# A change to a kernel

A Trainium2 kernel in raw Bass. Each change is traced through the code before it is run; then its result is given, and at the end why.

## The inputs

From the reference program:

~~~python
kernel_name = 'mk_adj_preln_d4_adj_r2_86c03c'
~~~

The reference program's inputs, by name, type and shape:

~~~text
x: float32 [4096, 64]
adj: float32 [4096, 4096]
L0_gnn_t: float32 [1]
L1_gnn_weight: float32 [64, 64]
L2_gnn_W: float32 [64, 64]
L2_gnn_b: float32 [64]
L3_gnn_W_gat: float32 [64, 64]
L3_gnn_a_gat: float32 [128, 1]
L3_gnn_w_ih_e: float32 [192, 128]
L3_gnn_w_hh_e: float32 [192, 64]
L3_gnn_b_ih_e: float32 [192]
L3_gnn_b_hh_e: float32 [192]
L3_gnn_w_ih_n: float32 [192, 64]
L3_gnn_w_hh_n: float32 [192, 64]
L3_gnn_b_ih_n: float32 [192]
L3_gnn_b_hh_n: float32 [192]
~~~

## The kernel

This version passes the check below. Parts that the changes do not touch are left out, as marked.

~~~python
from contextlib import ExitStack
import numpy as np
import concourse.bass as bass
from concourse import mybir
F32 = mybir.dt.float32
F32R = mybir.dt.float32r
BF16 = mybir.dt.bfloat16
ALU = mybir.AluOpType
ACT = mybir.ActivationFunctionType
AX_X = mybir.AxisListType.X
P = 128
EPS = 1e-5
F_CONST, B_CONST, R_CONST = 1.0, 0.1, 0.01
ALPHA = 0.2
NEG_INF = -9000000000000000.0
ABSENT = -3.0e38
def gnn_stack(nc, x, adj, bd1, w2s, b2, wgat_t2, a2, wih_n_t, b_in, we1, we2, haug, out):
    N, D = x.shape
    RT = N // P
    IT = 4
    BLK = IT * P
    NB = N // BLK
    NQ = 4
    QC = N // NQ
    NT = N // P
    NS = NT // 2
    SQ = NS // NQ
    G3 = 3 * D
    EV = G3 + 2
    GT = 4
    NG = NT // GT
    NSLOT = 4
    turned_dram = nc.dram_tensor("turned_adj", (NB, NG, P, GT * BLK), F32, kind="Internal").ap()
    turned_chunks = turned_dram.rearrange("b (q g) p n -> b q p g n", q=NQ)
    adj_blocks = adj.rearrange("(b t p) j -> b p t j", t=IT, p=P)
    x_rows = x.rearrange("(t p) d -> p t d", p=P)
    out_rows = out.rearrange("(b t p) d -> b p t d", t=IT, p=P)
    with ExitStack() as ctx:
        def sb(name, shape, dt=F32):
            return ctx.enter_context(nc.sbuf_tensor(name, shape, dt))
        def sem(name):
            return ctx.enter_context(nc.semaphore(name))
        PS = ctx.enter_context(nc.psum_tensor("PS", [P, 8, 512], F32))
        TURN, ACC_A, ACC_P, ACC_M, ACC_N, TAIL, TAIL2 = 0, 2, 3, 4, 5, 6, 7
        G4 = PS[:, 4:8, :]
        U4 = PS[:, 0:2, 0:2 * G3].rearrange("p b (h g) -> p b h g", h=2)
        G1, U1 = PS[:, 6:7, :], PS[:, 0, :]
        WIDE = 1
        nat = sb("nat", [P, NQ, IT, QC])
        chunk = nat[:].rearrange("p q t (k n) -> p q (t k) n", n=BLK)
        spill = sb("spill", [P, NSLOT * GT * BLK])
        groups = spill[:].rearrange("p (g k n) -> p g k n", g=NSLOT, k=GT)
        H3T = spill[0:D, 0:N]
# ... lines 54 to 57 left out
        X = sb("X", [P, RT, D])
        H_buf = sb("H_buf", [P, RT * 2 * D])
        H01 = H_buf[:].rearrange("p (t d) -> p t d", t=RT)
        H3 = H_buf[:, 0:RT * D].rearrange("p (t d) -> p t d", t=RT)
        RH, PN, NN, OO = (H_buf[:, RT * D + k * 2 * IT * D:RT * D + (k + 1) * 2 * IT * D]
                          .rearrange("p (k t d) -> p k t d", k=2, t=IT) for k in range(4))
        H2 = sb("H2", [P, RT, D])
        H3HL = sb("H3HL", [P, RT, 2 * D], F32R)
# ... lines 66 to 71 left out
        b2_sb = sb("b2_sb", [P, D])
# ... lines 73 to 83 left out
        LG = 8
        xc = sb("xc", [P, LG, D])
        sq = sb("sq", [P, LG, D])
        st = sb("st", [P, 5, LG])
        hrow = sb("hrow", [P, IT, D])
        wrow = sb("wrow", [P, IT, D])
# ... lines 90 to 100 left out
        V = sb("V", [P, IT, 3])
        E = sb("E", [P, IT, 3])
        sm = sb("sm", [P, 4, IT])
        row_term = sb("row_term", [P, 2, IT])
        pr = sb("pr", [P, IT, 2])
        T1 = sb("T1", [P, IT, G3])
        TH = sb("TH", [P, 2, IT, 2 * D])
# ... lines 108 to 110 left out
        nat_loaded = [sem(f"nat_loaded{i}") for i in range(NQ)]
# ... lines 112 to 115 left out
        turned = sem("turned")
        spilled = [sem(f"spilled{i}") for i in range(NSLOT)]
        step_used = sem("step_used")
        even_out = sem("even_out")
        odd_out = sem("odd_out")
        signs_done = sem("signs_done")
        above_done = sem("above_done")
# ... lines 123 to 127 left out
        var_ready = sem("var_ready")
        std_ready = sem("std_ready")
        h_ready = sem("h_ready")
        tail_ready = sem("tail_ready")
        rows_ready = sem("rows_ready")
        hT_made = sem("hT_made")
        hT_saved = sem("hT_saved")
# ... lines 135 to 150 left out
        block = ctx.enter_context(nc.Block())
        def over_blocks(eng, body, last_apart):
            body(0, True, False)
            with eng.Fori(1, NB - 1 if last_apart else NB) as b:
                body(b, False, False)
            if last_apart:
                body(NB - 1, False, True)
        def either_way(eng, pass3):
            eng.wait_ge(any_below_ready, 1)
            some = eng.value_load(any_below[0:1, 0:1], min_val=0, max_val=1)
            with eng.If(some != 0):
                pass3(True)
            with eng.Else():
                pass3(False)
        def sums_saved(b, below):
            return 2 * NB + b * (4 if below else 2)
        def group_free(eng, b, g):
            if not (isinstance(b, int) and b == 0 and g < NSLOT):
                eng.wait_ge(spilled[g % NSLOT], 16 * (b * (NG // NSLOT) + g // NSLOT))
        def all_spilled(eng):
            for k in range(NSLOT):
                eng.wait_ge(spilled[k], 16 * (NG // NSLOT) * NB)
        @block.sync
        def _(sp):
            for g in range(RT // LG):
                sp.dma_start(X[:, g * LG:(g + 1) * LG, :], x_rows[:, g * LG:(g + 1) * LG, :]).then_inc(x_loaded[g], 16)
            sp.dma_start(bd1_sb[:], bd1).then_inc(bd1_loaded, 16)
            def load_adj(b, q):
                sp.dma_start(nat[:, q, :, :], adj_blocks[b, :, :, q * QC:(q + 1) * QC]).then_inc(nat_loaded[q], 16)
            def spill_group(b, g):
                sp.wait_ge(even_out, b * NS + (g + 1) * GT // 2)
                sp.wait_ge(odd_out, b * NS + (g + 1) * GT // 2)
                sp.dma_start(turned_dram[b, g], spill[:, (g % NSLOT) * GT * BLK:(g % NSLOT + 1) * GT * BLK])\
                  .then_inc(spilled[g % NSLOT], 16)
            def load_turned(b, q):
                sp.dma_start(chunk[:, q, :, :].rearrange("p (g k) n -> p g (k n)", k=GT),
                             turned_chunks[b, q]).then_inc(nat_loaded[q], 16)
            for q in range(NQ):
                load_adj(0, q)
            with sp.Fori(1, NB) as b:
                for q in range(NQ):
                    spill_group(b - 1, 2 * q)
                    spill_group(b - 1, 2 * q + 1)
                    sp.wait_ge(turned, (b - 1) * NT + (q + 1) * 2 * SQ + 4)
                    load_adj(b, q)
            for g in range(NG):
                spill_group(NB - 1, g)
            for k in range(NSLOT):
                sp.wait_ge(spilled[k], 16 * (NG // NSLOT) * (NB - 1))
            sp.wait_ge(turned, NB * NT)
            sp.wait_ge(signs_done, NB * NQ * IT)
            sp.wait_ge(above_done, NB * NQ * IT)
            for q in range(NQ):
                load_turned(0, q)
            all_spilled(sp)
            for p in (1, 2):
                if p == 2:
                    for q in range(NQ):
                        sp.wait_ge(step_used, (NB - 1) * NS + (q + 1) * SQ)
                        load_turned(0, q)
                with sp.Fori(1, NB) as b:
                    for q in range(NQ):
                        sp.wait_ge(step_used, ((p - 1) * NB + b - 1) * NS + (q + 1) * SQ)
                        load_turned(b, q)
        @block.gpsimd
        def _(pool):
            nc.gpsimd.memset(ident[:], 0.0)
            pool.drain()
            nc.gpsimd.affine_select(out=ident[:], in_=ident[:], compare_op=ALU.not_equal, fill=1.0, base=0,
                                    pattern=[[-1, P]], channel_multiplier=1).then_inc(ident_made, 1)
            with nc.allow_non_contiguous_dma(reason="the diagonal"):
                loads = [(w2s_sb, w2s), (wg_sb, wgat_t2), (a2_sb, a2), (wn_sb, wih_n_t),
                         (we1_sb, we1), (we2_sb, we2), (haug_sb, haug),
                         (b2_sb, b2.to_broadcast([P, D])), (b_in_sb, b_in.to_broadcast([P, D]))]
                for dst, src in loads:
                    pool.dma_start(dst[:, 0:src.shape[1]], src).then_inc(w_loaded, 16)
                diag = bass.AP(tensor=adj.tensor, offset=adj.offset, ap=[[N + 1, P], [P * (N + 1), RT], [1, 1]])
                pool.dma_start(dN[:].rearrange("p (t o) -> p t o", o=1), diag).then_inc(w_loaded, 16)
            with pool.Fori(0, NB) as b:
                pool.wait_ge(out_ready, b * IT + IT)
                pool.dma_start(out_rows[b], X[:, bass.ds(b * IT, IT), :]).then_inc(stored, 16)
            pool.wait_ge(stored, 16 * NB)
        N_LOADS = 10
        @block.tensor
        def _(pe):
            def turn(b, s):
                if s % SQ == 0:
                    pe.wait_ge(nat_loaded[(s // SQ) % NQ], 16 * (b + s // NS + 1))
                for c in (2 * s, 2 * s + 1):
                    q, k = (c // (2 * SQ)) % NQ, c % (2 * SQ)
                    for it in range(IT):
                        ins = pe.transpose(PS[:, TURN + c % 2, it * P:(it + 1) * P],
                                           nat[:, q, it, k * P:(k + 1) * P], ident[:])
                    ins.then_inc(turned, 1)
            def products(p, b, s, below):
                cs = (2 * s, 2 * s + 1)
                for c in cs:
                    A = groups[:, (c // GT) % NSLOT, c % GT, :] if p == 0 else chunk[:, c // (2 * SQ), c % (2 * SQ), :]
                    if p == 0:
                        ins = pe.matmul(PS[:, ACC_A, :], H01[:, c, :], A, start=c == 0, stop=c == NT - 1)
                    else:
                        half = slice(D * (c % 2), D * (c % 2) + D)
                        ins = pe.matmul(PS[half, ACC_A, :], (H2, H3)[p - 1][:, c, :], A, start=c < 2, stop=c >= NT - 2)
                if p == 2:
                    if s == NS - 1:
                        ins.then_inc(sums_a, 1)
                    for c in cs if below else ():
                        half = slice(D * (c % 2), D * (c % 2) + D)
                        pe.matmul(PS[half, ACC_N, :], H3[:, c, :], low[:, c % 4, :], start=c < 2, stop=c >= NT - 2)
                    if s == 0 and not (isinstance(b, int) and b == 0):
                        pe.wait_ge(acc_saved, sums_saved(b, below))
                    for c in cs:
                        ins = pe.matmul(PS[:, ACC_P, :], H3HL[:, c, :], pos[:, c % 8, :], start=c == 0, stop=c == NT - 1)
                    for c in cs if below else ():
                        ins = pe.matmul(PS[:, ACC_M, :], H3HL[:, c, :], neg[:, c % 4, :], start=c == 0, stop=c == NT - 1)
                if p > 0:
                    ins.then_inc(step_used, 1)
                elif s == NS - 1:
                    ins.then_inc(acc_full, 1)
            def tail12(p, b):
                pe.wait_ge(acc_saved, p * NB + b + 1)
                for it in range(IT):
                    rows = saved[:, 0, it * P:(it + 1) * P]
                    w, n = ((bd1_sb, 2 * D), (w2s_sb, D))[p]
                    ins = pe.matmul(PS[:, TAIL, it * n:(it + 1) * n], rows, w[:], start=True, stop=True)
                ins.then_inc(tail_ready, 1)
            def turn_h3(b):
                for it in range(IT):
                    ins = pe.transpose(PS[0:D, TAIL2, it * P:(it + 1) * P], hrow[:, it, :], ident[:])
                ins.then_inc(hT_made, 1)
            def tail3(b, it, below):
                cols = slice(it * P, (it + 1) * P)
                if it == 0:
                    pe.wait_ge(acc_saved, sums_saved(b + 1, below))
                    pe.wait_ge(hT_block, b + 1)
                elif below:
                    pe.wait_ge(pn_ready, b * IT + it)
                G = G1[:, 0, :] if below else G4[:, it, :]
                U = U1[:, 0:G3] if below else U4[:, it // 2, it % 2, :]
                pe.matmul(G, hT[:, cols], haug_sb[:], start=True, stop=False, skip_group_check=True)
                pe.matmul(G[:, D:D + EV], saved[:, 1, cols], we1_sb[:], start=False, stop=not below, skip_group_check=True)
                if below:
                    pe.matmul(G[:, D:D + EV], saved[:, 2, cols], we2_sb[:], start=False, stop=True, skip_group_check=True)
                    pe.matmul(U1[:, G3:2 * G3], saved[:, 3, cols], v2_sb[:], start=True, stop=True)
                ins = pe.matmul(U, saved[:, 0, cols], v2_sb[:], start=True, stop=True)
                if below or it == IT - 1:
                    ins.then_inc(tail_ready, 1)
            def widen_diag(b):
                pe.wait_ge(diag_made, b + 1)
                pe.matmul(PS[0:D, WIDE, :], ones[:], diag_sq[:].rearrange("p t q -> p (t q)"),
                          start=True, stop=True).then_inc(diag_wide, 1)
            def pass_block(p, below=False):
                def body(b, first, last):
                    for s in range(NS):
                        if p == 0:
                            pe.wait_ge(even_out, b * NS + s + 1)
                            pe.wait_ge(odd_out, b * NS + s + 1)
                            if not (last and s == NS - 1):
                                turn(b, s + 1)
                        elif s % SQ == 0:
                            pe.wait_ge(nat_loaded[s // SQ], 16 * (p * NB + b + 1))
                        if p == 2 and s == 0:
                            widen_diag(b)
                        if s == 0 and not first:
                            pe.wait_ge(acc_saved, p * NB + b if p < 2 else sums_saved(b - 1, below) + (2 if below else 1))
                        if first and p == 0 and (2 * s) % LG == 0:
                            pe.wait_ge(h_ready, 2 * s // LG + 1)
                        if first and p > 0 and s == 0:
                            pe.wait_ge(rows_ready, p * NB)
                        if p == 2:
                            pe.wait_ge(masked, b * NS + s + 1)
                        if not first and p == 1 and s == 8:
                            pe.wait_ge(rows_ready, NB + b)
                        products(p, b, s, below)
                        if not first and p < 2 and s == 2:
                            tail12(p, b - 1)
                        if not first and p == 1 and s == 8:
                            turn_h3(b - 1)
                        if not first and p == 2 and s in ((1, 4, 7, 10) if below else (1, 2, 3, 4)):
                            tail3(b - 1, (s - 1) // (3 if below else 1), below)
                return body
            pe.wait_ge(ident_made, 1)
            pe.wait_ge(consts_made, 1)
# ... lines 334 to 336 left out
            pe.wait_ge(w_loaded, 16 * N_LOADS)
            pe.matmul(PS[:, TAIL2, 0:2], wg_sb[:], a2_sb[:], start=True, stop=True)
            pe.matmul(PS[:, TAIL2, 2:2 + G3], wg_sb[:], wn_sb[:], start=True, stop=True).then_inc(prod_made, 1)
            tail12(0, NB - 1)
            pe.wait_ge(below_counted, 1)
            pe.matmul(PS[0:1, TAIL2, 0:1], below_p[:], ones[:, 0:1], start=True, stop=True).then_inc(below_summed, 1)
            over_blocks(pe, pass_block(1), False)
            tail12(1, NB - 1)
            pe.wait_ge(rows_ready, 2 * NB)
            turn_h3(NB - 1)
            pe.wait_ge(hT_saved, NB)
            def pass3(below):
                over_blocks(pe, pass_block(2, below), False)
                for it in range(IT):
                    tail3(NB - 1, it, below)
            either_way(pe, pass3)
        @block.scalar
        def _(act):
            def out_even(b, s):
                g, k = divmod(2 * s, GT)
                act.wait_ge(turned, b * NT + 2 * s + 1)
                if k == 0:
                    group_free(act, b, g)
                nc.scalar.copy(groups[:, g % NSLOT, k, :], PS[:, TURN, :]).then_inc(even_out, 1)
            def count_signs(b, s, first):
                q, it = s // SQ, s % SQ
                act.drain()
                if s == 0 and not first:
                    act.wait_ge(counts_taken, b)
                nc.scalar.activation(junk_a[:], nat[:, q, it, :], ACT.Sign,
                                     accum_out=sgn_blk[:, it, q:q + 1]).then_inc(signs_done, 1)
            def save(p, b):
                act.wait_ge(*((acc_full, b + 1) if p == 0 else (step_used, (b + 1) * NS)))
                nc.scalar.copy(saved[:, 0, :], PS[:, ACC_A, :]).then_inc(acc_saved, 1)
            def deviations(n_before, tiles):
                act.wait_ge(var_ready, n_before + 1)
                nc.scalar.activation(st[:, 3, 0:tiles], st[:, 2, 0:tiles], ACT.Sqrt, bias=eps_sb[:],
                                     scale=1.0 / D).then_inc(std_ready, 1)
            def save_h3t(b):
                act.wait_ge(hT_made, b + 1)
                nc.scalar.copy(H3T[:, bass.ds(b * BLK, BLK)], PS[0:D, TAIL2, :]).then_inc(hT_saved, 1)
            def fetch_hT(b):
                nc.scalar.copy(hT[0:D, :], H3T[:, bass.ds(b * BLK, BLK)]).then_inc(hT_block, 1)
            def a1(u, G, n):
                act.wait_ge(v_ready, u + 1)
                nc.scalar.activation(E[:, 0:n, :], V[:, 0:n, :], ACT.Exp)
                nc.scalar.activation(TH[:, 0, 0:n, :], G[:, :, D:3 * D], ACT.Tanh, scale=0.5).then_inc(e_ready, 1)
            def a2_(u, U, n):
                act.wait_ge(p_ready, u + 1)
                for k in range(n):
                    src = U[:, 0:G3] if n == 1 else U[:, k // 2, k % 2, :]
                    ins = nc.scalar.activation(T1[:, k, :], src, ACT.Copy, scale=pr[:, k, 0:1])
                ins.then_inc(t_ready, 1)
            def a3(u, n):
                act.wait_ge(g_ready, u + 1)
                nc.scalar.activation(TH[:, 1, 0:n, :], T1[:, 0:n, 0:2 * D], ACT.Tanh, scale=0.5).then_inc(r_ready, 1)
            def a4(u, n):
                act.wait_ge(pn_ready, u + 1)
                nc.scalar.activation(NN[:, :, 0:n, :], PN[:, :, 0:n, :], ACT.Tanh).then_inc(n_ready, 1)
# ... lines 396 to 412 left out
            def pass_block(p, below=False):
                def body(b, first, last):
                    for s in range(NS):
                        if p == 0:
                            out_even(b, s)
                        if not first and s == 0 and p < 2:
                            save(p, b - 1)
                        if p == 0 and first and s // SQ + 1 < RT // LG and s % 2 == 0:
                            deviations(2 * (s // SQ + 1) + s % SQ // 2, LG)
                        if p == 0:
                            count_signs(b, s, first)
                        if not first and p < 2 and s == 5:
                            deviations(2 * (RT // LG) + p * NB + b - 1, IT)
                        if not first and p == 1 and s == 10:
                            save_h3t(b - 1)
                        if p == 2:
                            if not first:
                                tail3_step(b - 1, s, below)
                            if s == (NS - 2 if below else 9):
                                fetch_hT(b)
                return body
            act.wait_ge(consts_made, 1)
            for n in range(2):
                deviations(n, LG)
            over_blocks(act, pass_block(0), True)
            save(0, NB - 1)
            deviations(2 * (RT // LG) + NB - 1, IT)
            all_spilled(act)
            over_blocks(act, pass_block(1), False)
# ... lines 442 to 445 left out
            def pass3(below):
                over_blocks(act, pass_block(2, below), False)
                for s in range(NS):
                    tail3_step(NB - 1, s, below)
            either_way(act, pass3)
        @block.vector
        def _(dve):
            def wide(col, n):
                return col.rearrange("p (t o) -> p t o", o=1).to_broadcast([P, n, D])
            def norm_a(src, tiles):
                dve.tensor_reduce(st[:, 0, 0:tiles], src, AX_X, ALU.add)
                dve.drain()
                dve.tensor_scalar(st[:, 1, 0:tiles], st[:, 0, 0:tiles], 1.0 / D, None, ALU.mult)
                dve.drain()
                dve.tensor_tensor(xc[:, 0:tiles, :], src, wide(st[:, 1, 0:tiles], tiles), ALU.subtract)
                dve.drain()
                dve.tensor_tensor(sq[:, 0:tiles, :], xc[:, 0:tiles, :], xc[:, 0:tiles, :], ALU.mult)
                dve.drain()
                dve.tensor_reduce(st[:, 2, 0:tiles], sq[:, 0:tiles, :], AX_X, ALU.add).then_inc(var_ready, 1)
            def norm_b(dst, tiles, n_before):
                dve.wait_ge(std_ready, n_before + 1)
                dve.reciprocal(st[:, 4, 0:tiles], st[:, 3, 0:tiles])
                dve.drain()
                return dve.scalar_tensor_tensor(dst, xc[:, 0:tiles, :], 0.0, wide(st[:, 4, 0:tiles], tiles),
                                                ALU.max, ALU.mult)
            def out_odd(b, s):
                g, k = divmod(2 * s + 1, GT)
                dve.wait_ge(turned, b * NT + 2 * s + 2)
                if k == 1:
                    group_free(dve, b, g)
                dve.tensor_copy(groups[:, g % NSLOT, k, :], PS[:, TURN + 1, :]).then_inc(odd_out, 1)
            def count_above(b, s):
                q, it = s // SQ, s % SQ
                dve.drain()
                dve.tensor_scalar(junk_v[:], nat[:, q, it, :], 0.0, None, ALU.is_gt, ALU.add,
                                  accum_out=pos_blk[:, it, q:q + 1]).then_inc(above_done, 1)
            def take_counts(b):
                dve.drain()
                dve.wait_ge(signs_done, (b + 1) * NQ * IT)
                dve.tensor_reduce(sgn_n[:, bass.ds(b * IT, IT)], sgn_blk[:], AX_X, ALU.add)
                dve.tensor_reduce(pos_n[:, bass.ds(b * IT, IT)], pos_blk[:], AX_X, ALU.add).then_inc(counts_taken, 1)
            def tail1_a(b):
                t = bass.ds(b * IT, IT)
                dve.wait_ge(tail_ready, b + 1)
                Q = PS[:, TAIL, :].rearrange("p (t n) -> p t n", t=IT)
                dve.tensor_tensor(wrow[:], Q[:, :, 0:D], H01[:, t, 0:D], ALU.mult)
                dve.tensor_tensor(X[:, t, :], X[:, t, :], Q[:, :, D:2 * D], ALU.add)
                dve.drain()
                dve.tensor_reduce(row_term[:, 0, :], wrow[:], AX_X, ALU.add)
                dve.drain()
                dve.tensor_scalar(row_term[:, 1, :], row_term[:, 0, :], -R_CONST, F_CONST, ALU.mult, ALU.add)
                dve.drain()
                dve.tensor_tensor(X[:, t, :], X[:, t, :], wide(row_term[:, 1, :], IT), ALU.add)
                dve.drain()
                norm_a(X[:, t, :], IT)
            def tail1_b(b):
                norm_b(H2[:, bass.ds(b * IT, IT), :], IT, 2 * (RT // LG) + b).then_inc(rows_ready, 1)
            def tail2_a(b):
                t = bass.ds(b * IT, IT)
                dve.wait_ge(tail_ready, NB + b + 1)
                Q = PS[:, TAIL, 0:IT * D].rearrange("p (t n) -> p t n", t=IT)
                dve.tensor_tensor(X[:, t, :], X[:, t, :], b2_sb[:].rearrange("p (o d) -> p o d", o=1).to_broadcast([P, IT, D]), ALU.add)
                dve.drain()
                dve.tensor_tensor(X[:, t, :], X[:, t, :], Q, ALU.add)
                dve.drain()
                norm_a(X[:, t, :], IT)
            def tail2_b(b):
                t = bass.ds(b * IT, IT)
                norm_b(hrow[:], IT, 2 * (RT // LG) + NB + b)
                dve.drain()
                dve.tensor_copy(H3[:, t, :], hrow[:])
                dve.tensor_copy(H3HL[:, t, 0:D], hrow[:])
                dve.drain()
                dve.tensor_tensor(H3HL[:, t, D:2 * D], hrow[:], H3HL[:, t, 0:D].bitcast(F32), ALU.subtract).then_inc(rows_ready, 1)
            def mask(b, s, below):
                b, s = b + s // NS, s % NS
                if s % SQ == 0:
                    dve.wait_ge(nat_loaded[s // SQ], 16 * (2 * NB + b + 1))
                dve.wait_ge(step_used, NB * NS + b * NS + s + 1 - (2 if below else 4))
                cs = (2 * s, 2 * s + 1)
                for c in cs:
                    A = chunk[:, c // (2 * SQ), c % (2 * SQ), :]
                    ins = dve.tensor_scalar(pos[:, c % 8, :], A, 0.0, None, ALU.is_gt)
                for c in cs if below else ():
                    A = chunk[:, c // (2 * SQ), c % (2 * SQ), :]
                    dve.tensor_scalar(neg[:, c % 4, :], A, 0.0, None, ALU.is_lt)
                    dve.tensor_scalar(low[:, c % 4, :], A, 0.0, None, ALU.min)
                if below:
                    dve.drain()
                for c in cs if below else ():
                    A = chunk[:, c // (2 * SQ), c % (2 * SQ), :]
                    ins = dve.tensor_scalar(A, A, 0.0, None, ALU.max)
                ins.then_inc(masked, 1)
            def make_diag(b):
                dve.tensor_tensor(diag_sq[:], ident[:].rearrange("p (o q) -> p o q", o=1).to_broadcast([P, IT, P]),
                                  dN[:, bass.ds(b * IT, IT)].rearrange("p (t o) -> p t o", o=1).to_broadcast([P, IT, P]),
                                  ALU.mult).then_inc(diag_made, 1)
            def own_terms(b, below):
                dve.drain()
                dve.wait_ge(diag_wide, b + 1)
                W = PS[0:D, WIDE, :]
                for k, op in ((0, ALU.max), (1, ALU.is_gt), (2, ALU.is_lt), (3, ALU.min))[:4 if below else 2]:
                    dve.scalar_tensor_tensor(own[0:D, k, :], W, 0.0, H3T[:, bass.ds(b * BLK, BLK)], op, ALU.mult)
            def save3(b, below):
                dve.drain()
                dve.wait_ge(sums_a, b + 1)
                for n, (k, bank) in enumerate(((0, ACC_A), (3, ACC_N), (1, ACC_P), (2, ACC_M)) if below
                                              else ((0, ACC_A), (1, ACC_P))):
                    if n == 1:
                        dve.wait_ge(step_used, (NB + b + 1) * NS)
                    dve.tensor_tensor(saved[:, k, :], PS[:, bank, :], own[:, k, :], ALU.subtract).then_inc(acc_saved, 1)
            def last_dim(ap, n, w):
                return ap.rearrange("p (t o) -> p t o", o=1).to_broadcast([P, n, w])
            def d1(u, t, G, n):
                dve.wait_ge(tail_ready, 2 * NB + u + 1)
                ev = G[:, :, 4 * D:4 * D + 2]
                dve.tensor_scalar(V[:, 0:n, 0:2], ev, ALPHA, None, ALU.mult)
# ... lines 563 to 569 left out
                dve.drain()
                dve.tensor_tensor(V[:, 0:n, :], V[:, 0:n, :], last_dim(sm[:, 0, 0:n], n, 3), ALU.subtract).then_inc(v_ready, 1)
            def d2(u, t, n):
                dve.wait_ge(e_ready, u + 1)
                dve.tensor_tensor(V[:, 0:n, :], E[:, 0:n, :], cnt[:, t, :], ALU.mult)
                dve.drain()
                dve.tensor_reduce(sm[:, 1, 0:n], V[:, 0:n, :], AX_X, ALU.add)
                dve.drain()
                dve.reciprocal(sm[:, 2, 0:n], sm[:, 1, 0:n])
                dve.drain()
                dve.tensor_tensor(pr[:, 0:n, :], E[:, 0:n, 0:2], last_dim(sm[:, 2, 0:n], n, 2), ALU.mult).then_inc(p_ready, 1)
            def d3(u, G, n, below):
                dve.wait_ge(t_ready, u + 1)
                if below:
                    dve.scalar_tensor_tensor(T1[:, 0, :], U1[:, G3:2 * G3], pr[:, 0, 1:2], T1[:, 0, :], ALU.mult, ALU.add)
                    dve.drain()
                dve.tensor_tensor(T1[:, 0:n, 0:2 * D], T1[:, 0:n, 0:2 * D], G[:, :, 6 * D:8 * D], ALU.add).then_inc(g_ready, 1)
                dve.tensor_tensor(T1[:, 0:n, 2 * D:G3], T1[:, 0:n, 2 * D:G3],
                                  b_in_sb[:].rearrange("p (o d) -> p o d", o=1).to_broadcast([P, n, D]), ALU.add)
            def d4(u, G, n):
                dve.wait_ge(r_ready, u + 1)
                for k, hn in ((0, G[:, :, 0:D]), (1, G[:, :, 5 * D:6 * D])):
                    dve.scalar_tensor_tensor(RH[:, k, 0:n, :], TH[:, k, 0:n, 0:D], 1.0, hn, ALU.add, ALU.mult)
                dve.drain()
                dve.scalar_tensor_tensor(PN[:, 1, 0:n, :], RH[:, 1, 0:n, :], 0.5, T1[:, 0:n, 2 * D:G3], ALU.mult, ALU.add)
                dve.scalar_tensor_tensor(PN[:, 0, 0:n, :], RH[:, 0, 0:n, :], 0.5, G[:, :, 3 * D:4 * D], ALU.mult, ALU.add)\
                    .then_inc(pn_ready, 1)
            def d5(u, t, n):
                dve.wait_ge(n_ready, u + 1)
                for k in range(2):
                    dve.tensor_tensor(OO[:, k, 0:n, :], H3[:, t, :], NN[:, k, 0:n, :], ALU.subtract)
                dve.drain()
                for k in range(2):
                    dve.scalar_tensor_tensor(OO[:, k, 0:n, :], TH[:, k, 0:n, D:2 * D], 1.0, OO[:, k, 0:n, :], ALU.add, ALU.mult)
            def d6(t, n):
                dve.drain()
                dve.tensor_tensor(OO[:, 0, 0:n, :], OO[:, 0, 0:n, :], OO[:, 1, 0:n, :], ALU.add)
                dve.tensor_tensor(NN[:, 0, 0:n, :], NN[:, 0, 0:n, :], NN[:, 1, 0:n, :], ALU.add)
                dve.drain()
                dve.scalar_tensor_tensor(RH[:, 0, 0:n, :], OO[:, 0, 0:n, :], 0.5, NN[:, 0, 0:n, :], ALU.mult, ALU.add)
                dve.drain()
                dve.tensor_tensor(RH[:, 1, 0:n, :], RH[:, 0, 0:n, :], last_dim(dN[:, t], n, D), ALU.mult)
                dve.drain()
                dve.tensor_tensor(X[:, t, :], X[:, t, :], RH[:, 1, 0:n, :], ALU.add).then_inc(out_ready, n)
            def tail3_step(b, s, below):
                if below:
# ... lines 616 to 630 left out
                if k == (2 if below else 3):
                    d5(u, t, n)
                if k == (2 if below else 4):
                    d6(t, n)
            def pass_block(p, below=False):
                def body(b, first, last):
                    for s in range(NS):
                        if p == 0:
                            out_odd(b, s)
                        if p == 0 and first and (g := s // SQ + 1) < RT // LG:
                            if s % SQ == 0:
                                first_norm(g)
                            if s % SQ == 2:
                                second_norm(g)
                        if p == 0:
                            count_above(b, s)
                            if s == NS - 1:
                                take_counts(b)
                        if p < 2 and not first and s == 3:
                            (tail1_a, tail2_a)[p](b - 1)
                        if p < 2 and not first and s == 6:
                            (tail1_b, tail2_b)[p](b - 1)
                        if p == 2:
                            if s == 0 and not first:
                                save3(b - 1, below)
                            ahead = 0 if below else 2
                            if first and s == 0:
                                for k in range(ahead):
                                    mask(b, k, below)
                            if s == 1:
                                own_terms(b, below)
                            if not (last and s + ahead >= NS):
                                mask(b, s + ahead, below)
                            if not first:
                                tail3_step(b - 1, s, below)
                            if s == 5 and not last:
                                make_diag(b + 1)
                return body
            def first_norm(g):
                t = slice(g * LG, (g + 1) * LG)
                dve.wait_ge(x_loaded[g], 16)
                norm_a(X[:, t, :], LG)
                norm_b(H01[:, t, 0:D], LG, 2 * g)
                dve.drain()
                dve.scalar_tensor_tensor(X[:, t, :], H01[:, t, 0:D], -B_CONST, X[:, t, :], ALU.mult, ALU.add)
            def second_norm(g):
                t = slice(g * LG, (g + 1) * LG)
                dve.drain()
                norm_a(X[:, t, :], LG)
                norm_b(H01[:, t, D:2 * D], LG, 2 * g + 1).then_inc(h_ready, 1)
            def take_products():
                dve.wait_ge(w_loaded, 16 * N_LOADS)
                dve.wait_ge(prod_made, 1)
                for w, k in ((we1_sb, 0), (we2_sb, 1)):
                    dve.tensor_copy(w[:, G3:G3 + 1], PS[:, TAIL2, k:k + 1])
                    dve.tensor_copy(w[:, G3 + 1:EV], PS[:, TAIL2, 1 - k:2 - k])
                dve.tensor_copy(v2_sb[:], PS[:, TAIL2, 2:2 + G3])
            def count_rows():
                dve.drain()
                dve.tensor_scalar(dsign[:, 0, :], dN[:], 0.0, None, ALU.is_gt)
                dve.tensor_scalar(dsign[:, 1, :], dN[:], 0.0, None, ALU.is_lt)
                dve.tensor_tensor(sgn_n[:], pos_n[:], sgn_n[:], ALU.subtract)
                dve.drain()
                dve.tensor_reduce(below_p[:], sgn_n[:], AX_X, ALU.add).then_inc(below_counted, 1)
                dve.tensor_tensor(cnt[:, :, 0], pos_n[:], dsign[:, 0, :], ALU.subtract)
                dve.tensor_tensor(cnt[:, :, 1], sgn_n[:], dsign[:, 1, :], ALU.subtract)
                dve.drain()
                dve.tensor_tensor(sgn_n[:], cnt[:, :, 0], cnt[:, :, 1], ALU.add)
                dve.tensor_scalar(pen[:], cnt[:, :, 0:2], 0.0, ABSENT, ALU.is_equal, ALU.mult)
                dve.drain()
                dve.tensor_scalar(cnt[:, :, 2], sgn_n[:], -1.0, float(N), ALU.mult, ALU.add)
                dve.wait_ge(below_summed, 1)
                dve.tensor_scalar(any_below[:], PS[0:1, TAIL2, 0:1], 0.0, None, ALU.not_equal).then_inc(any_below_ready, 1)
            dve.memset(eps_sb[:], EPS)
            dve.memset(ones[:], 1.0)
            dve.memset(hT[:], 1.0)
            dve.memset(V[:], NEG_INF).then_inc(consts_made, 1)
            first_norm(0)
            second_norm(0)
            over_blocks(dve, pass_block(0), True)
            tail1_a(NB - 1)
            tail1_b(NB - 1)
            take_products()
            count_rows()
            over_blocks(dve, pass_block(1), False)
            tail2_a(NB - 1)
            tail2_b(NB - 1)
            all_spilled(dve)
            dve.memset(own, 0.0)
            make_diag(0)
            dve.wait_ge(hT_saved, NB)
            def pass3(below):
                over_blocks(dve, pass_block(2, below), True)
                save3(NB - 1, below)
                for s in range(NS):
                    tail3_step(NB - 1, s, below)
            either_way(dve, pass3)
def kernel(**inputs):
    import concourse.bacc as bacc
    from concourse.bass_utils import run_bass_kernel_spmd
    a = {k: np.asarray(v) for k, v in inputs.items()}
    D = a["x"].shape[1]
# ... lines 733 to 759 left out
    for name, v in arrays.items():
        v = np.ascontiguousarray(v)
        maps[f"in_{name}"] = v
        args.append(nc.dram_tensor(f"in_{name}", v.shape, mybir.dt.from_np(v.dtype), kind="ExternalInput").ap())
    out = nc.dram_tensor("out", a["x"].shape, F32, kind="ExternalOutput").ap()
# ... lines 765 to 768 left out
~~~

## The check

Each version is built for the chip and then run in the instruction-level simulator with its race detector on. The run must end, and the outputs must be finite and agree with the reference within bounds. A version can fail by a data race, a semaphore race, a deadlock, NaN or inf, wrong values, a read of memory that it has not written, or a refusal by the build. The simulator fills memory that was never written with NaN and refuses most reads of bytes that still belong to an earlier tile.

## Change 1, to the kernel above

~~~diff
--- before.py
+++ after.py
@@ -32,6 +32,8 @@
     NSLOT = 4
     turned_dram = nc.dram_tensor("turned_adj", (NB, NG, P, GT * BLK), F32, kind="Internal").ap()
     turned_chunks = turned_dram.rearrange("b (q g) p n -> b q p g n", q=NQ)
+    turned_back = bass.AP(tensor=turned_dram.tensor, offset=turned_chunks[NB - 1].offset,
+                          ap=[[-NT * P * BLK, NB]] + [list(d) for d in turned_chunks[0].ap])
     adj_blocks = adj.rearrange("(b t p) j -> b p t j", t=IT, p=P)
     x_rows = x.rearrange("(t p) d -> p t d", p=P)
     out_rows = out.rearrange("(b t p) d -> b p t d", t=IT, p=P)
@@ -167,9 +169,15 @@
         def group_free(eng, b, g):
             if not (isinstance(b, int) and b == 0 and g < NSLOT):
                 eng.wait_ge(spilled[g % NSLOT], 16 * (b * (NG // NSLOT) + g // NSLOT))
-        def all_spilled(eng):
-            for k in range(NSLOT):
-                eng.wait_ge(spilled[k], 16 * (NG // NSLOT) * NB)
+        def all_spilled(eng, slots=range(NSLOT)):
+            for k in slots:
+                eng.wait_ge(spilled[k], 16 * ((NG // NSLOT) * NB - 1))
+        def block_of(p, i):
+            return i if p != 1 else NB - 1 - i
+        def step_of(p, s):
+            return s if p != 1 else (s + NS // 2) % NS
+        def loads_done(p, i, q):
+            return 16 * (p * NB + i + 1 - (0 if p == 0 else p - 1 + (q >= NQ // 2)))
         @block.sync
         def _(sp):
             for g in range(RT // LG):
@@ -182,9 +190,9 @@
                 sp.wait_ge(odd_out, b * NS + (g + 1) * GT // 2)
                 sp.dma_start(turned_dram[b, g], spill[:, (g % NSLOT) * GT * BLK:(g % NSLOT + 1) * GT * BLK])\
                   .then_inc(spilled[g % NSLOT], 16)
-            def load_turned(b, q):
+            def load_turned(chunks, b, q):
                 sp.dma_start(chunk[:, q, :, :].rearrange("p (g k) n -> p g (k n)", k=GT),
-                             turned_chunks[b, q]).then_inc(nat_loaded[q], 16)
+                             chunks[b, q]).then_inc(nat_loaded[q], 16)
             for q in range(NQ):
                 load_adj(0, q)
             with sp.Fori(1, NB) as b:
@@ -193,25 +201,27 @@
                     spill_group(b - 1, 2 * q + 1)
                     sp.wait_ge(turned, (b - 1) * NT + (q + 1) * 2 * SQ + 4)
                     load_adj(b, q)
-            for g in range(NG):
+            for g in range(NG - NSLOT):
                 spill_group(NB - 1, g)
-            for k in range(NSLOT):
-                sp.wait_ge(spilled[k], 16 * (NG // NSLOT) * (NB - 1))
-            sp.wait_ge(turned, NB * NT)
-            sp.wait_ge(signs_done, NB * NQ * IT)
-            sp.wait_ge(above_done, NB * NQ * IT)
             for q in range(NQ):
-                load_turned(0, q)
-            all_spilled(sp)
-            for p in (1, 2):
-                if p == 2:
-                    for q in range(NQ):
-                        sp.wait_ge(step_used, (NB - 1) * NS + (q + 1) * SQ)
-                        load_turned(0, q)
-                with sp.Fori(1, NB) as b:
-                    for q in range(NQ):
-                        sp.wait_ge(step_used, ((p - 1) * NB + b - 1) * NS + (q + 1) * SQ)
-                        load_turned(b, q)
+                if q < NQ // 2:
+                    all_spilled(sp, (2 * q, 2 * q + 1))
+                sp.wait_ge(turned, min((NB - 1) * NT + (q + 1) * 2 * SQ + 4, NB * NT))
+                if q == NQ - 1:
+                    sp.wait_ge(signs_done, NB * NQ * IT)
+                    sp.wait_ge(above_done, NB * NQ * IT)
+                load_turned(turned_back, 0 if q < NQ // 2 else 1, q)
+            for q in range(NQ // 2):
+                sp.wait_ge(step_used, NS // 2 + (q + 1) * SQ)
+                load_turned(turned_back, 1, q)
+            with sp.Fori(2, NB) as i:
+                for k in range(NQ):
+                    sp.wait_ge(step_used, (i - 1) * NS + (k + 1) * SQ)
+                    load_turned(turned_back, i, (k + NQ // 2) % NQ)
+            with sp.Fori(1, NB) as b:
+                for q in range(NQ):
+                    sp.wait_ge(step_used, (NB + b - 1) * NS + (q + 1) * SQ)
+                    load_turned(turned_chunks, b, q)
         @block.gpsimd
         def _(pool):
             nc.gpsimd.memset(ident[:], 0.0)
@@ -231,6 +241,7 @@
                 pool.dma_start(out_rows[b], X[:, bass.ds(b * IT, IT), :]).then_inc(stored, 16)
             pool.wait_ge(stored, 16 * NB)
         N_LOADS = 10
+        TAIL_STEPS = (3, 4, 5, 6, 7, 9)
         @block.tensor
         def _(pe):
             def turn(b, s):
@@ -242,15 +253,16 @@
                         ins = pe.transpose(PS[:, TURN + c % 2, it * P:(it + 1) * P],
                                            nat[:, q, it, k * P:(k + 1) * P], ident[:])
                     ins.then_inc(turned, 1)
-            def products(p, b, s, below):
-                cs = (2 * s, 2 * s + 1)
+            def products(p, b, s, below, first):
+                kept = p == 1 and first and s < NS // 2
+                cs = (2 * step_of(p, s), 2 * step_of(p, s) + 1)
                 for c in cs:
-                    A = groups[:, (c // GT) % NSLOT, c % GT, :] if p == 0 else chunk[:, c // (2 * SQ), c % (2 * SQ), :]
+                    A = groups[:, (c // GT) % NSLOT, c % GT, :] if p == 0 or kept else chunk[:, c // (2 * SQ), c % (2 * SQ), :]
                     if p == 0:
                         ins = pe.matmul(PS[:, ACC_A, :], H01[:, c, :], A, start=c == 0, stop=c == NT - 1)
                     else:
                         half = slice(D * (c % 2), D * (c % 2) + D)
-                        ins = pe.matmul(PS[half, ACC_A, :], (H2, H3)[p - 1][:, c, :], A, start=c < 2, stop=c >= NT - 2)
+                        ins = pe.matmul(PS[half, ACC_A, :], (H2, H3)[p - 1][:, c, :], A, start=s == 0, stop=s == NS - 1)
                 if p == 2:
                     if s == NS - 1:
                         ins.then_inc(sums_a, 1)
@@ -307,8 +319,9 @@
                             pe.wait_ge(odd_out, b * NS + s + 1)
                             if not (last and s == NS - 1):
                                 turn(b, s + 1)
-                        elif s % SQ == 0:
-                            pe.wait_ge(nat_loaded[s // SQ], 16 * (p * NB + b + 1))
+                        elif s % SQ == 0 and not (p == 1 and first and s < NS // 2):
+                            q = step_of(p, s) // SQ
+                            pe.wait_ge(nat_loaded[q], loads_done(p, b, q))
                         if p == 2 and s == 0:
                             widen_diag(b)
                         if s == 0 and not first:
@@ -319,12 +332,12 @@
                             pe.wait_ge(rows_ready, p * NB)
                         if p == 2:
                             pe.wait_ge(masked, b * NS + s + 1)
-                        if not first and p == 1 and s == 8:
+                        if not first and p == 1 and s == 12:
                             pe.wait_ge(rows_ready, NB + b)
-                        products(p, b, s, below)
+                        products(p, b, s, below, first)
                         if not first and p < 2 and s == 2:
                             tail12(p, b - 1)
-                        if not first and p == 1 and s == 8:
+                        if not first and p == 1 and s == 12:
                             turn_h3(b - 1)
                         if not first and p == 2 and s in ((1, 4, 7, 10) if below else (1, 2, 3, 4)):
                             tail3(b - 1, (s - 1) // (3 if below else 1), below)
@@ -374,7 +387,7 @@
                                      scale=1.0 / D).then_inc(std_ready, 1)
             def save_h3t(b):
                 act.wait_ge(hT_made, b + 1)
-                nc.scalar.copy(H3T[:, bass.ds(b * BLK, BLK)], PS[0:D, TAIL2, :]).then_inc(hT_saved, 1)
+                nc.scalar.copy(H3T[:, bass.ds(block_of(1, b) * BLK, BLK)], PS[0:D, TAIL2, :]).then_inc(hT_saved, 1)
             def fetch_hT(b):
                 nc.scalar.copy(hT[0:D, :], H3T[:, bass.ds(b * BLK, BLK)]).then_inc(hT_block, 1)
             def a1(u, G, n):
@@ -421,9 +434,9 @@
                             deviations(2 * (s // SQ + 1) + s % SQ // 2, LG)
                         if p == 0:
                             count_signs(b, s, first)
-                        if not first and p < 2 and s == 5:
+                        if not first and p < 2 and s == TAIL_STEPS[-1]:
                             deviations(2 * (RT // LG) + p * NB + b - 1, IT)
-                        if not first and p == 1 and s == 10:
+                        if not first and p == 1 and s == 13:
                             save_h3t(b - 1)
                         if p == 2:
                             if not first:
@@ -484,43 +497,57 @@
                 dve.wait_ge(signs_done, (b + 1) * NQ * IT)
                 dve.tensor_reduce(sgn_n[:, bass.ds(b * IT, IT)], sgn_blk[:], AX_X, ALU.add)
                 dve.tensor_reduce(pos_n[:, bass.ds(b * IT, IT)], pos_blk[:], AX_X, ALU.add).then_inc(counts_taken, 1)
-            def tail1_a(b):
+            def norm_step(src, tiles, k):
+                dve.drain()
+                if k == 0:
+                    dve.tensor_reduce(st[:, 0, 0:tiles], src, AX_X, ALU.add)
+                    dve.drain()
+                    dve.tensor_scalar(st[:, 1, 0:tiles], st[:, 0, 0:tiles], 1.0 / D, None, ALU.mult)
+                if k == 1:
+                    dve.tensor_tensor(xc[:, 0:tiles, :], src, wide(st[:, 1, 0:tiles], tiles), ALU.subtract)
+                    dve.drain()
+                    dve.tensor_tensor(sq[:, 0:tiles, :], xc[:, 0:tiles, :], xc[:, 0:tiles, :], ALU.mult)
+                if k == 2:
+                    dve.tensor_reduce(st[:, 2, 0:tiles], sq[:, 0:tiles, :], AX_X, ALU.add).then_inc(var_ready, 1)
+            def tail1_step(b, k):
                 t = bass.ds(b * IT, IT)
-                dve.wait_ge(tail_ready, b + 1)
-                Q = PS[:, TAIL, :].rearrange("p (t n) -> p t n", t=IT)
-                dve.tensor_tensor(wrow[:], Q[:, :, 0:D], H01[:, t, 0:D], ALU.mult)
-                dve.tensor_tensor(X[:, t, :], X[:, t, :], Q[:, :, D:2 * D], ALU.add)
-                dve.drain()
-                dve.tensor_reduce(row_term[:, 0, :], wrow[:], AX_X, ALU.add)
-                dve.drain()
-                dve.tensor_scalar(row_term[:, 1, :], row_term[:, 0, :], -R_CONST, F_CONST, ALU.mult, ALU.add)
-                dve.drain()
-                dve.tensor_tensor(X[:, t, :], X[:, t, :], wide(row_term[:, 1, :], IT), ALU.add)
-                dve.drain()
-                norm_a(X[:, t, :], IT)
-            def tail1_b(b):
-                norm_b(H2[:, bass.ds(b * IT, IT), :], IT, 2 * (RT // LG) + b).then_inc(rows_ready, 1)
-            def tail2_a(b):
-                t = bass.ds(b * IT, IT)
-                dve.wait_ge(tail_ready, NB + b + 1)
-                Q = PS[:, TAIL, 0:IT * D].rearrange("p (t n) -> p t n", t=IT)
-                dve.tensor_tensor(X[:, t, :], X[:, t, :], b2_sb[:].rearrange("p (o d) -> p o d", o=1).to_broadcast([P, IT, D]), ALU.add)
-                dve.drain()
-                dve.tensor_tensor(X[:, t, :], X[:, t, :], Q, ALU.add)
-                dve.drain()
-                norm_a(X[:, t, :], IT)
-            def tail2_b(b):
-                t = bass.ds(b * IT, IT)
-                norm_b(hrow[:], IT, 2 * (RT // LG) + NB + b)
-                dve.drain()
-                dve.tensor_copy(H3[:, t, :], hrow[:])
-                dve.tensor_copy(H3HL[:, t, 0:D], hrow[:])
-                dve.drain()
-                dve.tensor_tensor(H3HL[:, t, D:2 * D], hrow[:], H3HL[:, t, 0:D].bitcast(F32), ALU.subtract).then_inc(rows_ready, 1)
+                if k == 0:
+                    dve.wait_ge(tail_ready, b + 1)
+                    Q = PS[:, TAIL, :].rearrange("p (t n) -> p t n", t=IT)
+                    dve.tensor_tensor(wrow[:], Q[:, :, 0:D], H01[:, t, 0:D], ALU.mult)
+                    dve.tensor_tensor(X[:, t, :], X[:, t, :], Q[:, :, D:2 * D], ALU.add)
+                if k == 1:
+                    dve.drain()
+                    dve.tensor_reduce(row_term[:, 0, :], wrow[:], AX_X, ALU.add)
+                    dve.drain()
+                    dve.tensor_scalar(row_term[:, 1, :], row_term[:, 0, :], -R_CONST, F_CONST, ALU.mult, ALU.add)
+                    dve.drain()
+                    dve.tensor_tensor(X[:, t, :], X[:, t, :], wide(row_term[:, 1, :], IT), ALU.add)
+                if k in (2, 3, 4):
+                    norm_step(X[:, t, :], IT, k - 2)
+                if k == 5:
+                    norm_b(H2[:, t, :], IT, 2 * (RT // LG) + b).then_inc(rows_ready, 1)
+            def tail2_step(i, k):
+                t = bass.ds(block_of(1, i) * IT, IT)
+                if k == 0:
+                    dve.wait_ge(tail_ready, NB + i + 1)
+                    Q = PS[:, TAIL, 0:IT * D].rearrange("p (t n) -> p t n", t=IT)
+                    dve.tensor_tensor(X[:, t, :], X[:, t, :], b2_sb[:].rearrange("p (o d) -> p o d", o=1).to_broadcast([P, IT, D]), ALU.add)
+                    dve.drain()
+                    dve.tensor_tensor(X[:, t, :], X[:, t, :], Q, ALU.add)
+                if k in (2, 3, 4):
+                    norm_step(X[:, t, :], IT, k - 2)
+                if k == 5:
+                    norm_b(hrow[:], IT, 2 * (RT // LG) + NB + i)
+                    dve.drain()
+                    dve.tensor_copy(H3[:, t, :], hrow[:])
+                    dve.tensor_copy(H3HL[:, t, 0:D], hrow[:])
+                    dve.drain()
+                    dve.tensor_tensor(H3HL[:, t, D:2 * D], hrow[:], H3HL[:, t, 0:D].bitcast(F32), ALU.subtract).then_inc(rows_ready, 1)
             def mask(b, s, below):
                 b, s = b + s // NS, s % NS
                 if s % SQ == 0:
-                    dve.wait_ge(nat_loaded[s // SQ], 16 * (2 * NB + b + 1))
+                    dve.wait_ge(nat_loaded[s // SQ], loads_done(2, b, s // SQ))
                 dve.wait_ge(step_used, NB * NS + b * NS + s + 1 - (2 if below else 4))
                 cs = (2 * s, 2 * s + 1)
                 for c in cs:
@@ -642,14 +669,12 @@
                                 first_norm(g)
                             if s % SQ == 2:
                                 second_norm(g)
+                        if p < 2 and not first and s in TAIL_STEPS:
+                            (tail1_step, tail2_step)[p](b - 1, TAIL_STEPS.index(s))
                         if p == 0:
                             count_above(b, s)
                             if s == NS - 1:
                                 take_counts(b)
-                        if p < 2 and not first and s == 3:
-                            (tail1_a, tail2_a)[p](b - 1)
-                        if p < 2 and not first and s == 6:
-                            (tail1_b, tail2_b)[p](b - 1)
                         if p == 2:
                             if s == 0 and not first:
                                 save3(b - 1, below)
@@ -708,13 +733,13 @@
             first_norm(0)
             second_norm(0)
             over_blocks(dve, pass_block(0), True)
-            tail1_a(NB - 1)
-            tail1_b(NB - 1)
+            for k in range(len(TAIL_STEPS)):
+                tail1_step(NB - 1, k)
             take_products()
             count_rows()
             over_blocks(dve, pass_block(1), False)
-            tail2_a(NB - 1)
-            tail2_b(NB - 1)
+            for k in range(len(TAIL_STEPS)):
+                tail2_step(NB - 1, k)
             all_spilled(dve)
             dve.memset(own, 0.0)
             make_diag(0)
~~~

### Trace

1. Hunks in order.
- `turned_back`: a DRAM access pattern over `turned_adj` with a first step of `-NT*P*BLK`.
- `all_spilled` now takes slots and waits for 16·((NG//NSLOT)·NB − 1). New helpers are `block_of`, `step_of` and `loads_done`.
- `load_turned` takes the chunk view; the SP tail is rewritten (`nat`, `spill`, `spilled`, `turned`, `signs_done`, `above_done`, `step_used`, `nat_loaded`).
- `TAIL_STEPS` is added; `products` gets `kept`, rotated steps and start/stop by `s`.
- PE waits use `loads_done`; `turn_h3` moves from s=8 to s=12 (TAIL2, `hrow`).
- ACT: `save_h3t` uses the reversed block; deviations move to s=9 and the save to s=13.
- DVE: the tails are split into six steps (`X`, `st`, `xc`, `sq`, `wrow`, `row_term`, `hrow`, H2, H3, H3HL) and placed before `count_above`; `mask` waits by `loads_done`.

2. Sizes. `G = PS bank` holds 8·D columns of 512, so D=64. `count_signs` uses `s % SQ` as `it`, and signs are awaited as NB·NQ·IT, so SQ=4, NS=16, NT=32, N=4096, NB=8, NG=8. A slot of `spill` is 2048 columns; `H3T` covers slots 0 and 1, partitions 0 to 63.

3. Spill counts. Each slot gets two spills per block for blocks 0 to 6, that is 14, and one for block 7 (`for g in range(NG - NSLOT)`), total 15·16=240. `all_spilled` asks 16·(2·8−1)=240. `group_free(7, 4..7)` asks 16·(14+1)=240, met by groups 0 to 3 of block 7, which SP issues before anything that depends on groups 4 to 7. No wait asks for 256, so nothing is starved.

4. Does the data left in `spill` match what pass 1 reads? `step_of(1, 0..7)` gives 8..15, c=16..31, and `(c // GT) % NSLOT` gives slots 0..3 holding groups 4..7 of block 7. `block_of(1,0)`=7. PE in pass 0 waited `even_out` and `odd_out` up to 7·16+16, so these writes are complete before the reads. Steps s=8..15 read c=0..15 from `chunk` quarters 0 and 1, loaded from `turned_back[0]`, block 7. All 32 tiles are covered once.

5. Does anything overwrite `spill` while pass 1 block 0 still reads it? The first `save_h3t(0)` waits `hT_made`≥1, incremented by `turn_h3(0)` in trip 1 at s=12, after all trip 0 matmuls. The Trainium skill's TensorE page states that MATMULs start and complete in program order, so the reads are finished. `dve.memset(own, 0.0)` follows `tail2_step(NB - 1, 0)`, which waits `tail_ready`≥16, after every pass 1 product. The definition lines of `own` and its neighbours are left out; that order covers `own` wherever in `spill` it lies.

6. `nat_loaded` by quarter. Pass 0 gives 8 loads each. Quarters 0 and 1: load 9 is trip 0, load 10 trip 1, then 11..16 for trips 2..7. Quarters 2 and 3: load 9 is trip 1, then 10..15 for trips 2..7. `loads_done(1, i, q)` gives 9+i for q<2 (9, 10, …, 16) and 8+i for q≥2 (9 at trip 1, 15 at trip 7). Pass 2 block 0 reuses trip 7, which is block 0: the formula gives 16 and 15. Block 1 asks 17 and 16, the first loads of the last SP loop. Block 7 asks 23 and 22, the totals. Every count agrees.

7. Overwriting `chunk` in pass 1. Trip 0 uses quarter 0 in s=8..11; SP waits `step_used`≥8+4=12, then 16 for quarter 1. For i=2 the order is q=2,3,0,1 with waits 20, 24, 28, 32; trip 1 reads q=2 in steps 17..20 and so on, exactly finished. Trip 7: waits 100..112 after trip 6. For pass 2, b=1 waits 132..144, after the PE steps of block 0, each of which waited `masked`; so DVE's readers are also done. A load on one quarter is issued only after PE waited for the previous one, so no two loads share a semaphore in flight.

8. Could the early loads at the end of pass 0 overwrite `nat` still being counted? The full `signs_done`/`above_done` waits now guard only q=3. For q=0 the wait is `turned`≥224+12=236, so tile 11, `turn(7,5)`, is done; PE issued it at s=4 after `even_out` and `odd_out` reached step 4. Those copies stand behind `count_signs(3)` and `count_above(3)` in the strict FIFO queues of ACT and DVE. Both count routines also drain before the next step's count. q=1 needs 244, q=2 needs 252: `turn(7,13)` follows copies at step 12, behind counts at step 11. The transposes of that quarter are earlier still. For q=3, min(260,256)=256 plus the explicit counts of 128. Moving the DVE tail before `count_above` keeps `count_above(s)` before `out_odd(s+1)`. The early overwrite is closed.

9. DRAM reads. Trip 0, q=0 needs groups 0 and 1 of block 7: slots 0 and 1 at 240. q=1 needs slots 2 and 3, awaited. q=2 and q=3 read block 6, groups 4..7, whose 14th increments lie below the 240 already awaited on all four slots. `NT*P*BLK` equals NG·P·GT·BLK, one block, so index i lands on block 7−i, and i=7 on offset 0: in bounds.

10. DVE tails. Step k=1 begins with `dve.drain()`, `norm_step` begins with one for each k, and `norm_step` k=0 and k=1 drain between dependent operations. `tail2_step` has nothing at k=1, yet k=2 drains before reducing `X`. k=5 waits `std_ready`; `xc` was drained at k=4. The split `st`, `xc` and `sq` have no other user between, because the first-norm work happens only in the first block. Each step is on DVE with SBUF outputs, and the PSUM operand remains one per instruction.

11. Deadlock over the tails in pass 0. DVE at s=9 waits for ACT deviations at s=9; ACT needs `var_ready` from DVE s=7 and `turned` for step 9, which PE issues at s=8 after both copies of step 8. DVE has already done `out_odd(9)`. No cycle. In pass 1 PE waits `rows_ready` at s=12 while DVE needs only `tail_ready` from s=2 and `std_ready` from ACT's deviations at s=9. ACT's s=13 save waits on that `turn_h3`, and its next `save` follows.

12. Reuse of `hrow`, TAIL and TAIL2. `tail2_step(i)` waits `tail_ready` 8+i+1, issued in trip i+1 after `turn_h3(i-1)` in trip i: `hrow` is read before it is rewritten. `tail12(1,b)` waits for ACT's save, which stands after deviations of b−1, which needed `var_ready` after DVE read TAIL. `turn_h3(b-1)` follows `acc_saved` NB+b, after `save_h3t(b-2)`. The banks are not touched by two engines at once.

13. Accumulation. `start=s == 0` marks c=16 and c=17 in trip order, one for each 64-partition half, so each half clears its own quadrants only; `stop` falls at s=15. Lower and upper halves remain independent, as the Trainium skill's PSUM page describes zero regions per bank and quadrant.

14. Reversed rows. `tail2_step(i)` writes X, H3 and H3HL at block 7−i, and `save_h3t` uses the same `block_of`; pass 2 reads by true block after `rows_ready`≥16 and `hT_saved`≥8. Left open are the builder's handling of `NB - 1 - i` for a loop register and of a negative DRAM step; the Trainium skill does not say. Parts of `kernel` and `tail3_step` are left out, and the tail steps there are not changed.

15. Weighing. No fault follows from the printed lines. The riskiest new access is the load into `nat` quarters 0 to 2 before all counts are finished, closed by `sp.wait_ge(turned, min((NB - 1) * NT + (q + 1) * 2 * SQ + 4, NB * NT))`. The remaining doubt is the reversed index at build. The version is expected to pass.

Verdict before the run: it passes the check (chance of passing: 83 in 100).

### Result

The version produced NaN or inf.

~~~text
NonfiniteError: turned_adj has 524288 nan elements, 100%
~~~

## Trying a fix

The message reports a read of `turned_adj` whose 524288 elements are all NaN. One `load_turned` moves 2 groups of 128 x 2048, which is 524288, so a whole quarter was never written. SP now ends with `for g in range(NG - NSLOT)`, so groups 4 to 7 of block 7 never reach DRAM. Pass 1 reads them from `spill`, but the last loop loads `turned_chunks[b, q]` at b=7, q=2 and 3, which are those groups; `H3T` has overwritten slots 0 and 1 by then. Step 3 balanced 15 spills per slot with 240 and missed this reader. The repair must still spill the four groups, and SP before pass 2, ACT before `H3T` and DVE before `own` must wait for 256. Spilling after the early loads keeps the early loads and the kept groups.

~~~diff
--- before.py
+++ after.py
@@ -170,7 +170,7 @@
             if not (isinstance(b, int) and b == 0 and g < NSLOT):
                 eng.wait_ge(spilled[g % NSLOT], 16 * (b * (NG // NSLOT) + g // NSLOT))
-        def all_spilled(eng, slots=range(NSLOT)):
+        def all_spilled(eng, slots=range(NSLOT), left=0):
             for k in slots:
-                eng.wait_ge(spilled[k], 16 * ((NG // NSLOT) * NB - 1))
+                eng.wait_ge(spilled[k], 16 * ((NG // NSLOT) * NB - left))
         def block_of(p, i):
             return i if p != 1 else NB - 1 - i
@@ -206,5 +206,5 @@
             for q in range(NQ):
                 if q < NQ // 2:
-                    all_spilled(sp, (2 * q, 2 * q + 1))
+                    all_spilled(sp, (2 * q, 2 * q + 1), 1)
                 sp.wait_ge(turned, min((NB - 1) * NT + (q + 1) * 2 * SQ + 4, NB * NT))
                 if q == NQ - 1:
@@ -212,4 +212,6 @@
                     sp.wait_ge(above_done, NB * NQ * IT)
                 load_turned(turned_back, 0 if q < NQ // 2 else 1, q)
+            for g in range(NG - NSLOT, NG):
+                spill_group(NB - 1, g)
             for q in range(NQ // 2):
                 sp.wait_ge(step_used, NS // 2 + (q + 1) * SQ)
@@ -219,4 +221,5 @@
                     sp.wait_ge(step_used, (i - 1) * NS + (k + 1) * SQ)
                     load_turned(turned_back, i, (k + NQ // 2) % NQ)
+            all_spilled(sp)
             with sp.Fori(1, NB) as b:
                 for q in range(NQ):
~~~

Each slot now gets 16 spills, 256 in all, and every later reader or overwriter waits for them. The early SP waits stay at 240 and precede the last four spills in program order; `group_free` at 240 precedes the copies that those spills await, so partial counts cannot mix. No engine needs 256 before SP issues the spills, so no cycle appears. What remains is a fault in pass 2 that the NaN hid, or an alias in the left-out lines. Chance of passing: 88 in 100.

The patched version passed the check.

The passing run confirms the missing spills as the fault; the patched version was not run on a chip. The patch cures it and keeps the early loads and the kept groups. It gives up ACT entering pass 1 before the last spills land. That `own` lies in `spill` rests on left-out lines. "`H3T` has overwritten slots 0 and 1" is true of partitions 0 to 63. The spills could also follow the two `step_used` loads, untested.

## Why change 1 failed

The rule comes from the code and the check: bytes of `turned_dram` must be written before they are read, in every pass that loads them. Before the change, `for g in range(NG):` wrote the whole last block and `all_spilled(sp)` held back its later loads. The Trainium skill's DMA page says only the completion semaphore orders two DMAs. A chip would be harmed too: pass 2 would mask and multiply whatever those DRAM bytes held (not run).

The trace in hindsight. Step 3 had the fact in hand: "No wait asks for 256, so nothing is starved". It tested the dropped spills only as a semaphore count and never asked who reads those groups of the last block in DRAM.

Step 9, headed "DRAM reads", checked only `turned_back`, in pass 1. No step traced the DRAM contents behind the last SP loop. Step 6 reached its final trip, "Block 7 asks 23 and 22, the totals", and counted that load without asking what bytes it brings; the counts are right, the bytes are not.

Setting the shortened spill loop beside the last trip of `load_turned(turned_chunks, b, q)` would have shown it. Step 14 is true of the rows: `rows_ready` and `hT_saved` cover X, H3, H3HL and `H3T`, but it does not reach the adjacency. Step 15's "No fault follows from the printed lines" is false. It named `nat` overwrites as the riskiest access; the fault lay in a write that had been removed.

To carry over. When a change drops some writes to a DRAM buffer, for instance because the next pass keeps that data on chip, list every later pass that loads the same range and check each trip that loads it against the writes that remain, contents as well as semaphore counts.
